# Value bias added at the value evacuation; value evacuation and the split of the projected queries moved to other engines

A Trainium2 kernel in raw Bass, reviewed for correctness before it was run.

## The reference

~~~python
import numpy as np
import jax
import jax.numpy as jnp
def _softmax(x, axis=-1):
    return jax.nn.softmax(x, axis=axis)
def _gelu(x):
    return jax.nn.gelu(x, approximate=True)
def _silu(x):
    return jax.nn.silu(x)
def _sigmoid(x):
    return jax.nn.sigmoid(x)
def _layernorm(x, axis=-1, eps=1e-05):
    m = jnp.mean(x, axis=axis, keepdims=True)
    v = jnp.var(x, axis=axis, keepdims=True)
    return (x - m) / jnp.sqrt(v + eps)
def _scatter_add(tgt, idx, src, axis=0):
    return tgt.at[idx].add(src)
def _segment_sum(src, seg, n):
    return jax.ops.segment_sum(src, seg, n)
kernel_name = 'mk_prb_d1_jaxref_r8_a4a056'
def setup_inputs(seed: int=0):
    np.random.seed(seed)
    _w = jnp.asarray
    def _L0_attn_setup():
        import math
        import jax, jax.numpy as jnp
        import numpy as np
        NUM_HEADS = 16
        D_MODEL = 128
        D_HEAD = 64
        D_SEQ = 256
        NUM_LAYERS = 24
        BATCH = 2
        key = jax.random.key(seed)
        ks = jax.random.split(key, 10)
        s = math.sqrt(0.02)
        residual = jax.random.normal(ks[0], (BATCH, D_SEQ, D_MODEL), dtype=jnp.float32)
        W_Q = jax.random.normal(ks[1], (NUM_HEADS, D_MODEL, D_HEAD), dtype=jnp.float32) * s
        W_K = jax.random.normal(ks[2], (NUM_HEADS, D_MODEL, D_HEAD), dtype=jnp.float32) * s
        W_V = jax.random.normal(ks[3], (NUM_HEADS, D_MODEL, D_HEAD), dtype=jnp.float32) * s
        W_O = jax.random.normal(ks[4], (NUM_HEADS * D_HEAD, D_MODEL), dtype=jnp.float32) * s
        W_O = W_O / math.sqrt(NUM_LAYERS)
        b_Q = jax.random.normal(ks[5], (NUM_HEADS, D_HEAD), dtype=jnp.float32) * s
        b_K = jax.random.normal(ks[6], (NUM_HEADS, D_HEAD), dtype=jnp.float32) * s
        b_V = jax.random.normal(ks[7], (NUM_HEADS, D_HEAD), dtype=jnp.float32) * s
        b_O = jax.random.normal(ks[8], (D_MODEL,), dtype=jnp.float32) * s
        return dict(residual=residual, W_Q=W_Q, W_K=W_K, W_V=W_V, W_O=W_O, b_Q=b_Q, b_K=b_K, b_V=b_V, b_O=b_O)
    _L0_attn_in = _L0_attn_setup()
    def _L0_ffn_setup():
        import jax, jax.numpy as jnp
        import numpy as np
        D_MODEL = 128
        DEPTH = 8
        M = 2 ** DEPTH
        N_INTERNAL = M - 1
        B, T = (8, 512)
        def _leaf_probs(gate):
            BT = gate.shape[0]
            lp = jnp.ones((BT, M), dtype=gate.dtype)
            for level in range(DEPTH):
                n = 2 ** level
                half = M // (2 * n)
                g = gate[:, n - 1:2 * n - 1]
                f = jnp.stack([1.0 - g, g], axis=-1)
                f = jnp.broadcast_to(f[..., None], (BT, n, 2, half))
                lp = lp * f.reshape(BT, M)
            return lp
        key = jax.random.key(seed)
        ks = jax.random.split(key, 7)
        x = jax.random.normal(ks[0], (B, T, D_MODEL), dtype=jnp.float32)
        Wq = jax.random.normal(ks[1], (D_MODEL, D_MODEL), dtype=jnp.float32) * 0.02
        routers = jax.random.normal(ks[2], (N_INTERNAL, D_MODEL), dtype=jnp.float32) * 0.02
        leaf_keys = jax.random.normal(ks[3], (M, D_MODEL), dtype=jnp.float32) * 0.02
        leaf_values = jax.random.normal(ks[4], (M, D_MODEL), dtype=jnp.float32) * 0.02
        Wout_w = jax.random.normal(ks[5], (D_MODEL, D_MODEL), dtype=jnp.float32) * 0.02
        Wout_b = jax.random.normal(ks[6], (D_MODEL,), dtype=jnp.float32) * 0.02
        return {'x': x, 'Wq': Wq, 'routers': routers, 'leaf_keys': leaf_keys, 'leaf_values': leaf_values, 'Wout_w': Wout_w, 'Wout_b': Wout_b}
    _L0_ffn_in = _L0_ffn_setup()
    _d = {'L0_attn_residual': _L0_attn_in['residual'], 'L0_attn_W_Q': _L0_attn_in['W_Q'], 'L0_attn_W_K': _L0_attn_in['W_K'], 'L0_attn_W_V': _L0_attn_in['W_V'], 'L0_attn_W_O': _L0_attn_in['W_O'], 'L0_attn_b_Q': _L0_attn_in['b_Q'], 'L0_attn_b_K': _L0_attn_in['b_K'], 'L0_attn_b_V': _L0_attn_in['b_V'], 'L0_attn_b_O': _L0_attn_in['b_O'], 'L0_ffn_Wq': _L0_ffn_in['Wq'], 'L0_ffn_routers': _L0_ffn_in['routers'], 'L0_ffn_leaf_keys': _L0_ffn_in['leaf_keys'], 'L0_ffn_leaf_values': _L0_ffn_in['leaf_values'], 'L0_ffn_Wout_w': _L0_ffn_in['Wout_w'], 'L0_ffn_Wout_b': _L0_ffn_in['Wout_b']}
    _x0 = _d['L0_attn_residual']
    _d['L0_attn_residual'] = jax.random.normal(jax.random.fold_in(jax.random.key(seed), 1), (32, 256, 128), dtype=_x0.dtype)
    del _x0
    return _d
def reference(L0_attn_residual, L0_attn_W_Q, L0_attn_W_K, L0_attn_W_V, L0_attn_W_O, L0_attn_b_Q, L0_attn_b_K, L0_attn_b_V, L0_attn_b_O, L0_ffn_Wq, L0_ffn_routers, L0_ffn_leaf_keys, L0_ffn_leaf_values, L0_ffn_Wout_w, L0_ffn_Wout_b):
    def _L0_attn_ref(residual, W_Q, W_K, W_V, W_O, b_Q, b_K, b_V, b_O):
        import math
        import jax, jax.numpy as jnp
        import numpy as np
        NUM_HEADS = 16
        D_MODEL = 128
        D_HEAD = 64
        D_SEQ = 256
        NUM_LAYERS = 24
        BATCH = 2
        Q = jnp.einsum('hmd,bsm->bshd', W_Q, residual) + b_Q
        K = jnp.einsum('hmd,bsm->bshd', W_K, residual) + b_K
        V = jnp.einsum('hmd,bsm->bshd', W_V, residual) + b_V
        QK = jnp.einsum('bqhd,bkhd->bhqk', Q, K)
        seq = residual.shape[1]
        causal = jnp.triu(jnp.ones((seq, seq), dtype=bool), k=1)
        QK_masked = jnp.where(causal, -jnp.inf, QK)
        soft = jax.nn.softmax(QK_masked / math.sqrt(D_HEAD), axis=-1)
        attn = jnp.einsum('bhqk,bkhd->bqhd', soft, V)
        multi_head = attn.reshape(attn.shape[0], attn.shape[1], NUM_HEADS * D_HEAD)
        return jnp.einsum('em,bqe->bqm', W_O, multi_head) + b_O
    def _L0_ffn_ref(x, Wq, routers, leaf_keys, leaf_values, Wout_w, Wout_b):
        import jax, jax.numpy as jnp
        import numpy as np
        D_MODEL = 128
        DEPTH = 8
        M = 2 ** DEPTH
        N_INTERNAL = M - 1
        B, T = (8, 512)
        def _leaf_probs(gate):
            BT = gate.shape[0]
            lp = jnp.ones((BT, M), dtype=gate.dtype)
            for level in range(DEPTH):
                n = 2 ** level
                half = M // (2 * n)
                g = gate[:, n - 1:2 * n - 1]
                f = jnp.stack([1.0 - g, g], axis=-1)
                f = jnp.broadcast_to(f[..., None], (BT, n, 2, half))
                lp = lp * f.reshape(BT, M)
            return lp
        Bv, Tv, d = x.shape
        q = jnp.einsum('btd,ed->bte', x, Wq)
        q_flat = q.reshape(Bv * Tv, d)
        gate = jax.nn.sigmoid(q_flat @ routers.T)
        leaf_prob = _leaf_probs(gate)
        ret = (leaf_prob @ leaf_values).reshape(Bv, Tv, d)
        return jnp.einsum('btd,ed->bte', ret, Wout_w) + Wout_b
    x = L0_attn_residual
    xn = _layernorm(x, axis=-1)
    x = x + _L0_attn_ref(xn, L0_attn_W_Q, L0_attn_W_K, L0_attn_W_V, L0_attn_W_O, L0_attn_b_Q, L0_attn_b_K, L0_attn_b_V, L0_attn_b_O) + _L0_ffn_ref(xn, L0_ffn_Wq, L0_ffn_routers, L0_ffn_leaf_keys, L0_ffn_leaf_values, L0_ffn_Wout_w, L0_ffn_Wout_b)
    return x
_drawn_inputs = setup_inputs
def setup_inputs(seed=0):
    import zlib
    import numpy as np
    out = dict(_drawn_inputs(seed))
    spreads = {}
    factors = {'L0_attn_b_K': 8.0,
     'L0_ffn_Wq': 8.0,
     'L0_ffn_routers': 8.0,
     'L0_ffn_leaf_values': 8.0,
     'L0_ffn_Wout_w': 8.0,
     'L0_ffn_Wout_b': 3.337}
    for name, (base, spread) in spreads.items():
        noise = np.random.default_rng([zlib.crc32(name.encode()), seed]).standard_normal(out[name].shape)
        drawn = base * np.exp(spread * noise) if base else spread * noise
        out[name] = jnp.asarray(drawn.astype(out[name].dtype))
    for name, factor in factors.items():
        out[name] = (out[name] * factor).astype(out[name].dtype)
    return out
~~~

## The kernel before

This version passed the check below.

Parts that the change does not touch are left out, as marked.

~~~python
import concourse.bass as bass
from concourse import mybir
from contextlib import ExitStack
def attention_and_tree_ffn(nc, x, wq_t, wk_t, wv, wo, bq_t, bk_t, bv_by_pair, bo, ffn_wq, routers_t,
                           leaf_values_t, wout_t, wout_b, out):
    f32 = mybir.dt.float32
    f32r = mybir.dt.float32r
    ALU = mybir.AluOpType
    ACT = mybir.ActivationFunctionType
    BATCH, SEQ, DM = x.shape
    HEADS, _, DH = wv.shape
    P = 128
    QT = SEQ // P
    PAIRS = HEADS // 2
    E = HEADS * DH
    NODES = routers_t.shape[1]
    LEAVES = NODES + 1
    DEPTH = LEAVES.bit_length() - 1
    LC = LEAVES // P
    SCALE = float(DH) ** -0.5
    EPS = 1e-5
    BLOCKS = 3 * P
    MASKED = -3.0e38
    VH = 512
    VQ = QT * E // VH
    PBUF = 4
    SLOTS = BATCH * PAIRS
    LOOP = 2 * PAIRS
    FIRST, START = -2, PAIRS
    TURNS = (SLOTS - START) // LOOP
    END = START + TURNS * LOOP
    T_LAG, V_LAG, O_LAG = 2, 4, 5
    SUM_SLOT = O_LAG - 1
    LAST = SLOTS + SUM_SLOT + 1
    TWOS = PAIRS // 2
    x_v = x.rearrange("b (t p) m -> b p t m", p=P)
    out_v = out.rearrange("b (t p) m -> b p t m", p=P)
    with ExitStack() as ctx:
        def sb(name, shape, dt=f32):
            return ctx.enter_context(nc.sbuf_tensor(name, shape, dt))
        def bank(name):
            return ctx.enter_context(nc.psum_tensor(name, [P, 512], f32))
        def sem(name):
            return ctx.enter_context(nc.semaphore(name))
        wqt = sb("wqt", [P, PAIRS, DM])
        wkt = sb("wkt", [P, PAIRS, DM])
        wv_f = sb("wv_f", [DM, E])
        wo_f = sb("wo_f", [P, PAIRS, DM])
        bqt = sb("bqt", [P, PAIRS])
        bkt = sb("bkt", [P, PAIRS])
        bv_t = sb("bv_t", [P, PAIRS])
        bv_wide = sb("bv_wide", [P, PAIRS, P])
        bo_b = sb("bo_b", [P, DM])
        wb_b = sb("wb_b", [P, DM])
        fwq = sb("fwq", [DM, DM])
        rt = sb("rt", [DM, LEAVES])
        lvt = sb("lvt", [DM, LEAVES])
        wot = sb("wot", [DM, DM])
# ... lines 59 to 65 left out
        wo_lo = sb("wo_lo", [P, PAIRS, DM], f32r)
        lw = sb("lw", [P, LC, DM])
        lw_hi = sb("lw_hi", [P, LC, DM], f32r)
        lw_lo = sb("lw_lo", [P, LC, DM], f32r)
# ... lines 70 to 134 left out
        rw_rounded = sem("rw_rounded")
        rw_split = sem("rw_split")
        wv_rounded = sem("wv_rounded")
        wv_split = sem("wv_split")
        wo_rounded = sem("wo_rounded")
        wo_split = sem("wo_split")
        bv_laid = sem("bv_laid")
        bvo_made = sem("bvo_made")
        lw_made = sem("lw_made")
        lw_kept = sem("lw_kept")
        lw_rounded = sem("lw_rounded")
        lw_split = sem("lw_split")
        out_bias_made = sem("out_bias_made")
        waits_over = sem("waits_over")
        x_in = [sem("x_in0"), sem("x_in1")]
# ... lines 150 to 198 left out
        def run(eng, slot):
# ... lines 200 to 204 left out
            for g in range(END, LAST + 1):
                slot(g, None)
        def is_pair(g):
            return 0 <= g < SLOTS
        def is_row(b):
# ... lines 210 to 212 left out
        def _(sp):
            def load(dst, src, s):
                sp.dma_start(dst, src).then_inc(s, 16)
            def load_x(b, turn):
# ... lines 217 to 220 left out
            def store(b, turn):
                wait(sp, out_made, b + 1, turn, 2)
                row = b if turn is None else turn * 2 + b
                sp.dma_start(out_v[bass.ds(row, 1)].rearrange("b p t m -> (b p) t m"), res[b % 2][:])\
                    .then_inc(stored[b % 2], 16)
            load_x(0, None)
            for i in range(2):
                half = slice(i * PAIRS // 2, (i + 1) * PAIRS // 2)
                load(wqt[:, half, :], wq_t[:, half, :], loaded_qk[i])
                load(wkt[:, half, :], wk_t[:, half, :], loaded_qk[i])
                if i == 0:
                    load(bqt[:], bq_t, loaded_biases)
                    load(bkt[:], bk_t, loaded_biases)
            load(fwq[:], ffn_wq, loaded_ffn)
            load(rt[:, 0:NODES], routers_t, loaded_ffn)
            load(wv_f[:].rearrange("m (h d) -> m h d", h=HEADS), wv.rearrange("h m d -> m h d"), loaded_v)
            load_x(1, None)
            load(lvt[:], leaf_values_t, loaded_leaves)
            load(wot[:], wout_t, loaded_leaves)
            load(wo_f[:], wo.rearrange("(c p) m -> p c m", p=P), loaded_out)
            load(bv_t[:], bv_by_pair, loaded_out)
            load(bo_b[:], bo[None, :].to_broadcast([P, DM]), loaded_out)
            load(wb_b[:], wout_b[None, :].to_broadcast([P, DM]), loaded_out)
            load_x(2, None)
            turns = (BATCH - 4) // 2
            with sp.Fori(0, turns) as turn:
                for b in range(2):
                    load_x(b + 3, turn)
                    store(b, turn)
            for b in range(2 * turns, BATCH):
                if b + 3 < BATCH:
                    load_x(b + 3, None)
                store(b, None)
            for i in range(2):
                sp.wait_ge(stored[i], 16 * BATCH // 2)
        a_banks = [ps_s[0], ps_s[1], ps_p[0], ps_p[1]]
        AH = 512 // DM
        def a_heads(n):
            first = n // 2 * 2 * AH + n % 2
            return slice(first, first + 2 * AH - 1, 2)
        def v_bank(b):
            return ps_w if b == 0 else ps_x
        @block.tensor
        def _(pe):
# ... lines 265 to 277 left out
            def make_query_bias():
                pe.wait_ge(by_head_made, 1)
                pe.wait_ge(loaded_qk[1], 2 * 16)
                for n in range(PAIRS):
                    last = nc.tensor.matmul(ps_o[:, 2 * n:2 * n + 2], wkt[:, n, :], by_head[:, 0, n, :],
                                            start=True, stop=True)
                last.then_inc(biases_made, 1)
            def make_key_bias():
                pe.wait_ge(biases_kept, 1)
                for n in range(PAIRS):
                    nc.tensor.matmul(ps_o[:, 2 * n:2 * n + 2], wqt[:, n, :], by_head[:, 1, n, :],
                                     start=True, stop=True)
                nc.tensor.matmul(ps_o[:, HEADS:2 * HEADS], ones[:],
                                 by_head[:, 2, :, :].rearrange("p n h -> p (n h)"), start=True, stop=True)\
                    .then_inc(biases_made, 1)
            def make_rw():
                pe.wait_ge(const_set, 1)
                pe.wait_ge(loaded_ffn, 2 * 16)
                nc.tensor.matmul(ps_w[:, 0:LEAVES], fwq[:], rt[:], start=True, stop=True).then_inc(rw_made, 1)
            def make_bvo():
                pe.wait_ge(bv_laid, 1)
                for n in range(PAIRS):
                    last = nc.tensor.matmul(ps_x[:, LC * DM:(LC + 1) * DM], bv_wide[:, n, :], wo_f[:, n, :],
                                            start=(n == 0), stop=(n == PAIRS - 1))
                last.then_inc(bvo_made, 1)
            def make_lw():
                pe.wait_ge(loaded_leaves, 2 * 16)
                pe.wait_ge(tanh_made, 1)
                for c in range(LC):
                    last = nc.tensor.matmul(ps_x[:, c * DM:(c + 1) * DM], lvt[:, c * P:(c + 1) * P], wot[:],
                                            start=True, stop=True)
                last.then_inc(lw_made, 1)
            def transpose_probabilities(g, turn):
                wait(pe, p_scaled, g + 1, turn, LOOP)
                for h in range(2):
                    wait(pe, pt_kept[h], g, turn, LOOP)
                    for n in range(BLOCKS // P):
                        last = nc.tensor.transpose(ps_p[h][:, n * P:(n + 1) * P],
                                                   p_sb[g % PBUF][:, h, n * P:(n + 1) * P], ident[:])
                    last.then_inc(pt_done[h], 1)
            def scores(g, turn):
                wait(pe, t_split, g + 1, turn, LOOP)
                i, b = g % 2, g // PAIRS % 2
                for h in range(2):
                    wait(pe, exp_done[h], g, turn, LOOP)
                    nc.tensor.matmul(ps_s[h][:, 0:P], t_sb[i][:, h, 0:P], xt_f[b][:, 0:P], start=True, stop=True)
                    split_product(ps_s[h][:, P:BLOCKS], t_hi[i][:, h, :], t_lo[i][:, h, :],
                                  xt_hi[b][:], xt_lo[b][:]).then_inc(s_done[h], 1)
            def project(g, turn):
                b, n = g // PAIRS, g % PAIRS
# ... lines 328 to 337 left out
            def attend(g, turn):
                b, n = g // PAIRS, g % PAIRS
                if n == 0:
                    wait(pe, v_kept, VQ * (b + 1), turn, 2 * VQ)
                for h in range(2):
                    wait(pe, pt_kept[h], g + 2, turn, LOOP)
                wait(pe, at_split, g // 2, turn, LOOP // 2)
                for j in range(2):
                    for k, (lo, hi, q) in enumerate(((0, 2 * P, 0), (2 * P, 3 * P, P))):
                        for h in range(2):
                            col = (2 * (n + j) + h) * DH
                            last = nc.tensor.matmul(ps_o[h * DH:(h + 1) * DH, j * SEQ + q:(j + 1) * SEQ],
# ... lines 350 to 352 left out
                                                    skip_group_check=True)
                last.then_inc(pv_done, 1)
            def project_out(g, turn):
                b, n, i = g // PAIRS, g % PAIRS, g // 2 % 2
# ... lines 357 to 374 left out
            def gate_logits(b, turn):
# ... lines 376 to 378 left out
                else:
                    wait(pe, v_kept, VQ * (b + 1), turn, 2 * VQ)
                for t in range(QT):
                    q = slice(t * P, (t + 1) * P)
# ... lines 383 to 385 left out
            def transpose_leaves(b, turn):
                wait(pe, leaf_made, b + 1, turn, 2)
                wait(pe, tanh_made, min(b + 2, BATCH), turn, 2)
                for c in range(LC):
                    for t in range(QT):
# ... lines 391 to 393 left out
            def leaves_out(b, turn):
                if b == 0:
                    pe.wait_ge(lw_split, 1)
                wait(pe, leaft_split, b + 1, turn, 2)
                for c in range(LC):
                    for w, leaf in ((lw_hi, leaf_hi), (lw_lo, leaf_hi), (lw_hi, leaf_lo)):
                        last = nc.tensor.matmul(ps_w[:, 0:SEQ], w[:, c, :], leaf[:, c, :], start=False, stop=False,
                                                skip_group_check=True)
                last.then_inc(leaves_done, 1)
            def transpose_x(b, turn):
                wait(pe, xn_made, b + 1, turn, 2)
                wait(pe, leaft_kept, b - 1, turn, 2)
                if b == 1:
                    pe.wait_ge(lw_kept, 1)
                    pe.wait_ge(out_bias_made, 1)
                for t in range(QT):
                    last = nc.tensor.transpose(ps_x[:, t * P:(t + 1) * P], xn[:, t, :], ident[:])
                last.then_inc(xt_done, 1)
            def row_bias(b, turn):
                wait(pe, xt_split, b + 1, turn, 2)
                if b == 0:
                    pe.wait_ge(biases_kept, 2)
                for t in range(QT):
                    last = nc.tensor.matmul(ps_x[:, t * HEADS:(t + 1) * HEADS], xt_f[b % 2][:, t * P:(t + 1) * P],
                                            kbias_f[:], start=True, stop=True)
                last.then_inc(row_done, 1)
            def values(b, j, turn):
                wait(pe, row_kept, b + 1, turn, 2)
                wait(pe, v_kept, VQ * b + j, turn, 2 * VQ)
                t, c = j // (E // VH), j % (E // VH)
                q = slice(t * P, (t + 1) * P)
                if b == 0 and j == 0:
                    pe.wait_ge(wv_split, 1)
                split_product(v_bank(b)[:], xt_hi[b % 2][:, q], xt_lo[b % 2][:, q], wv_hi[:, c * VH:(c + 1) * VH],
                              wv_lo[:, c * VH:(c + 1) * VH]).then_inc(v_done, 1)
            def slot(g, turn):
                b, n = g // PAIRS, g % PAIRS
# ... lines 431 to 436 left out
                if g == FIRST:
                    make_key_bias()
                    make_rw()
                    row_bias(0, None)
                if g == 0:
                    make_a(1)
# ... lines 443 to 448 left out
                if n == 3 and is_row(b + 1):
                    row_bias(b + 1, turn)
                if n >= VQ and 0 < b + 1 < BATCH:
                    values(b + 1, n - VQ, turn)
                if g == 1:
                    make_lw()
                    make_bvo()
                if 0 <= g < VQ:
                    values(0, g, None)
                if (g - V_LAG) % 2 == 0 and is_pair(g - V_LAG):
                    attend(g - V_LAG, turn)
                if n == 3 and is_row(b - 1):
                    leaves_out(b - 1, turn)
                if (g - O_LAG) % 2 == 0 and is_pair(g - O_LAG):
                    project_out(g - O_LAG, turn)
                if n == SUM_SLOT and is_row(b - 1):
                    transpose_out(b - 1, turn)
            make_a(0)
            pe.wait_ge(ident_made, 1)
            transpose_x(0, None)
            make_query_bias()
            run(pe, slot)
        @block.vector
        def _(dve):
            V = nc.vector
# ... lines 474 to 482 left out
            def split_a(n):
                h = a_heads(n)
                dve.wait_ge(a_rounded, n + 1)
                V.tensor_tensor(a_lo[:, h, :], a_banks[n][:].rearrange("p (h m) -> p h m", m=DM),
                                a_hi[:, h, :].bitcast(f32), ALU.subtract)\
                    .then_inc(a_split, 1)
            def keep_query_bias():
# ... lines 490 to 494 left out
                for t in range(QT):
                    last = V.tensor_copy(bqbk_sum[:, t, :], ps_o[:, HEADS:2 * HEADS])
                last.then_inc(biases_kept, 1)
            def split_weights(hi, lo, exact, rounded, split):
                dve.wait_ge(rounded, 1)
                V.tensor_tensor(lo, exact, hi.bitcast(f32), ALU.subtract).then_inc(split, 1)
            def lay_bv():
                dve.wait_ge(loaded_out, 4 * 16)
                V.tensor_copy(bv_wide[:], bv_t[:, :, None].to_broadcast([P, PAIRS, P])).then_inc(bv_laid, 1)
            def sum_out_bias():
                dve.wait_ge(bvo_made, 1)
                dve.wait_ge(lw_kept, 1)
                V.tensor_tensor(out_bias[:], ps_x[:, LC * DM:(LC + 1) * DM], bo_b[:], ALU.add)\
                    .then_inc(out_bias_made, 1)
                dve.wait_ge(out_bias_made, 1)
                V.tensor_tensor(out_bias[:], out_bias[:], wb_b[:], ALU.add).then_inc(out_bias_made, 1)
            def split_out_weights():
                split_weights(wo_hi[:], wo_lo[:], wo_f[:], wo_rounded, wo_split)
            def keep_transposed(g, turn):
                wait(dve, pt_done[0], g + 1, turn, LOOP)
                wait(dve, pv_done, g // 2 - 1, turn, LOOP // 2)
                V.tensor_copy(pt_sb[g % PBUF][:, 0, :], ps_p[0][:, 0:BLOCKS]).then_inc(pt_kept[0], 1)
            def invert_totals(g, turn):
                wait(dve, exp_done[0], g + 1, turn, LOOP)
                wait(dve, exp_done[1], g + 1, turn, LOOP)
                wait(dve, p_scaled, g - 1, turn, LOOP)
                V.reciprocal(inv[g % 2][:], total[g % 2][:]).then_inc(inv_made, 1)
            def mask_and_shift(g, turn):
# ... lines 523 to 530 left out
                def take_shift(h):
                    dve.wait_ge(top_made, count(2 * g + h + 1, turn, 2 * LOOP))
                    V.scalar_tensor_tensor(shift[i][:, h, :], top[i][:, h, :], -SCALE,
                                           row_d[b % 2][:, :, 2 * n + h], ALU.mult, ALU.add)\
                        .then_inc(shift_made, 1)
                wait(dve, s_done[0], g + 1, turn, LOOP)
                dve.sem_inc(waits_over, 1)
                mask_rows(0, 0)
                mask_rows(0, 1).then_inc(top_made, 1)
                wait(dve, s_done[1], g + 1, turn, LOOP)
                dve.sem_inc(waits_over, 1)
                mask_rows(1, 0)
                take_shift(0)
                mask_rows(1, 1).then_inc(top_made, 1)
                if is_pair(g + 1):
                    split_projected(g + 1, turn)
                take_shift(1)
            def round_projected(g, turn):
                i = g % 2
                wait(dve, t_kept, g + 1, turn, LOOP)
                wait(dve, s_done[1], g - 1, turn, LOOP)
                V.tensor_copy(t_hi[i][:], t_sb[i][:, :, P:SEQ]).then_inc(t_rounded, 1)
            def split_projected(g, turn):
                i = g % 2
                wait(dve, t_rounded, g + 1, turn, LOOP)
                V.tensor_tensor(t_lo[i][:], t_sb[i][:, :, P:SEQ], t_hi[i][:].bitcast(f32), ALU.subtract)\
                    .then_inc(t_split, 1)
            def row_stats(b, turn):
                wait(dve, x_in[b % 2], 16 * (b // 2 + 1), turn, 16)
                wait(dve, xn_made, b, turn, 2)
                for t in range(QT):
                    last = V.bn_stats(stats[:, t, :], xin[b % 2][:, t, :])
                last.then_inc(half_stats, 1)
# ... lines 564 to 576 left out
            def keep_xt(b, turn):
                i = b % 2
                wait(dve, xt_done, b + 1, turn, 2)
                wait(dve, s_done[1], PAIRS * (b - 1), turn, LOOP)
                V.tensor_copy(xt_f[i][:], ps_x[:, 0:SEQ]).then_inc(xt_kept, 1)
                wait(dve, xt_kept, 2 * b + 1, turn, 4)
                V.tensor_copy(xt_hi[i][:], xt_f[i][:]).then_inc(xt_kept, 1)
                wait(dve, xt_kept, 2 * b + 2, turn, 4)
                V.tensor_tensor(xt_lo[i][:], xt_f[i][:], xt_hi[i][:].bitcast(f32), ALU.subtract)\
                    .then_inc(xt_split, 1)
            def keep_row_bias(b, turn):
                i = b % 2
                wait(dve, row_done, b + 1, turn, 2)
                if b >= 2:
                    wait(dve, shift_made, 2 * PAIRS * (b - 1), turn, 2 * LOOP)
                V.tensor_tensor(row_b[:], ps_x[:, 0:QT * HEADS].rearrange("p (t h) -> p t h", t=QT),
                                bqbk_sum[:], ALU.add).then_inc(row_kept, 1)
                wait(dve, row_kept, b + 1, turn, 2)
                V.tensor_scalar(row_bs[:], row_b[:], SCALE, None, ALU.mult).then_inc(row_scaled, 1)
                wait(dve, row_scaled, 2 * b + 1, turn, 4)
                V.scalar_tensor_tensor(row_d[i][:], row_b[:], -SCALE, row_bs[:], ALU.mult, ALU.add)\
                    .then_inc(row_scaled, 1)
            def split_attended(g, turn):
                i = g // 2 % 2
                wait(dve, at_rounded, g // 2 + 1, turn, LOOP // 2)
                wait(dve, wo_done, g // 2 - 1, turn, LOOP // 2)
                V.tensor_tensor(at_lo[i][:].rearrange("p j q -> p (j q)"), ps_o[:],
                                at_hi[i][:].bitcast(f32).rearrange("p j q -> p (j q)"), ALU.subtract)\
                    .then_inc(at_split, 1)
            def round_leaves(b, turn):
# ... lines 607 to 609 left out
            def split_leaves(b, turn):
                wait(dve, leaft_rounded, b + 1, turn, 2)
                V.tensor_tensor(leaf_lo[:], leaf_t[:], leaf_hi[:].bitcast(f32), ALU.subtract)\
                    .then_inc(leaft_split, 1)
            def finish(b, turn):
                wait(dve, out_done, b + 1, turn, 2)
                wait(dve, res_made, b + 1, turn, 2)
                r = res[b % 2][:].rearrange("p t m -> p (t m)")
                V.tensor_tensor(r, ps_w[:, 0:QT * DM], r, ALU.add).then_inc(out_made, 1)
            def slot(g, turn):
                b, n = g // PAIRS, g % PAIRS
                if is_pair(g - 1):
                    invert_totals(g - 1, turn)
                if is_pair(g + 1):
                    round_projected(g + 1, turn)
                if n == SUM_SLOT + 1 and is_row(b - 1):
                    finish(b - 1, turn)
                if is_pair(g):
                    mask_and_shift(g, turn)
                elif is_pair(g + 1):
                    split_projected(g + 1, turn)
                if (g - O_LAG) % 2 == 0 and is_pair(g - O_LAG):
                    split_attended(g - O_LAG, turn)
                if is_pair(g - T_LAG):
                    keep_transposed(g - T_LAG, turn)
                if n == 0 and is_row(b + 1):
                    row_stats(b + 1, turn)
# ... lines 637 to 640 left out
                if n == 2 and is_row(b + 1):
                    keep_xt(b + 1, turn)
                if n == 2 and is_row(b - 1):
                    split_leaves(b - 1, turn)
                if n == 3 and is_row(b + 1):
                    keep_row_bias(b + 1, turn)
                if g == 0:
                    lay_bv()
                if g == 1:
                    split_a(2)
                    split_a(3)
                    sum_out_bias()
                if g == 2:
                    dve.wait_ge(lw_kept, 1)
                    V.tensor_copy(lw_hi[:], lw[:]).then_inc(lw_rounded, 1)
                    split_weights(lw_hi[:], lw_lo[:], lw[:], lw_rounded, lw_split)
                if g == 3:
                    split_out_weights()
            V.memset(rt[:, NODES:LEAVES], 0.0)
            V.memset(ones[:], 1.0).then_inc(const_set, 1)
            row_stats(0, None)
            lay_biases_by_head()
            normalize(0, None)
            keep_xt(0, None)
            split_a(0)
            split_a(1)
            keep_query_bias()
            split_weights(wv_hi[:], wv_lo[:], wv_f[:], wv_rounded, wv_split)
            keep_key_bias()
            keep_row_bias(0, None)
            split_weights(rw_hi[:], rw_lo[:], ps_w[:, 0:LEAVES], rw_rounded, rw_split)
            dve.wait_ge(mask_made, 1)
            run(dve, slot)
        @block.scalar
        def _(act):
            A = nc.scalar
            def round_a(n):
                h = a_heads(n)
                act.wait_ge(a_made, n + 1)
                A.activation(a_hi[:, h, :], a_banks[n][:].rearrange("p (h m) -> p h m", m=DM), ACT.Copy)\
                    .then_inc(a_rounded, 1)
            def round_rw():
                act.wait_ge(rw_made, 1)
                A.activation(rw_hi[:], ps_w[:, 0:LEAVES], ACT.Copy).then_inc(rw_rounded, 1)
            def keep_lw():
                act.wait_ge(lw_made, 1)
                A.activation(lw[:].rearrange("p c m -> p (c m)"), ps_x[:, 0:LC * DM], ACT.Copy,
                             scale=float(0.5 ** DEPTH)).then_inc(lw_kept, 1)
            def round_out_weights():
                act.wait_ge(loaded_out, 4 * 16)
                A.activation(wo_hi[:], wo_f[:], ACT.Copy).then_inc(wo_rounded, 1)
            def keep_transposed(g, h, turn):
                wait(act, pt_done[h], g + 1, turn, LOOP)
                wait(act, pv_done, g // 2 - 1, turn, LOOP // 2)
                A.activation(pt_sb[g % PBUF][:, h, :], ps_p[h][:, 0:BLOCKS], ACT.Copy).then_inc(pt_kept[h], 1)
            def exponentials(g, turn):
                i = g % 2
                wait(act, pt_done[1], g - PBUF + 1, turn, LOOP)
                wait(act, inv_made, g - 1, turn, LOOP)
                for h in range(2):
                    act.wait_ge(shift_made, count(2 * g + h + 1, turn, 2 * LOOP))
                    for t, (lo, hi) in enumerate(((0, P), (P, BLOCKS))):
                        last = A.activation(p_sb[g % PBUF][:, h, lo:hi], ps_s[h][:, lo:hi], ACT.Exp,
# ... lines 704 to 706 left out
            def keep_projected(g, turn):
                n = g % PAIRS
                wait(act, t_done, g + 1, turn, LOOP)
                wait(act, s_done[1], g - 1, turn, LOOP)
                for h in range(2):
                    last = A.activation(t_sb[g % 2][:, h, :], ps_t[:, h * SEQ:(h + 1) * SEQ], ACT.Identity,
                                        bias=qbias[:, 2 * n + h:2 * n + h + 1])
                last.then_inc(t_kept, 1)
            def keep_values(b, j, turn):
                t, c = j // (E // VH), j % (E // VH)
                wait(act, v_done, VQ * b + j + 1, turn, 2 * VQ)
                wait(act, pv_done, TWOS * (b - 1), turn, 2 * TWOS)
                A.activation(v_sb[b % 2][:, t, c * VH:(c + 1) * VH], v_bank(b)[:], ACT.Copy).then_inc(v_kept, 1)
            def round_attended(g, turn):
                wait(act, pv_done, g // 2 + 1, turn, LOOP // 2)
                wait(act, wo_done, g // 2 - 1, turn, LOOP // 2)
                A.activation(at_hi[g // 2 % 2][:].rearrange("p j q -> p (j q)"), ps_o[:], ACT.Copy)\
                    .then_inc(at_rounded, 1)
            def keep_sum(b, turn):
                wait(act, wo_done, TWOS * (b + 1), turn, 2 * TWOS)
                wait(act, out_done, b, turn, 2)
                A.activation(sum_t[:], ps_w[:, 0:SEQ], ACT.Copy).then_inc(sum_kept, 1)
            def gates(b, turn):
                wait(act, logits_done, b + 1, turn, 2)
                wait(act, branch_made, b, turn, 2)
                A.activation(th[:].rearrange("p t n -> p (t n)"), ps_x[:], ACT.Tanh, scale=0.5)\
                    .then_inc(tanh_made, 1)
            def keep_leaves(b, turn):
                wait(act, leaft_done, b + 1, turn, 2)
                wait(act, leaft_split, b, turn, 2)
                A.activation(leaf_t[:].rearrange("p c q -> p (c q)"), ps_x[:], ACT.Copy).then_inc(leaft_kept, 1)
            def slot(g, turn):
                b, n = g // PAIRS, g % PAIRS
                if n == SUM_SLOT and is_row(b - 1):
                    keep_sum(b - 1, turn)
                if is_pair(g):
                    exponentials(g, turn)
                if g == FIRST + 1:
                    round_rw()
                if is_pair(g + 2):
                    keep_projected(g + 2, turn)
                if is_pair(g - T_LAG):
                    keep_transposed(g - T_LAG, 1, turn)
                if n >= VQ and 0 < b + 1 < BATCH:
                    keep_values(b + 1, n - VQ, turn)
                if 0 <= g < VQ:
                    keep_values(0, g, None)
                if (g - V_LAG) % 2 == 0 and is_pair(g - V_LAG):
                    round_attended(g - V_LAG, turn)
                if n == 0 and is_row(b):
                    gates(b, turn)
                if n == 1 and is_row(b - 1):
                    keep_leaves(b - 1, turn)
# ... lines 760 to 762 left out
                if g == 2:
                    round_out_weights()
                if g == 1:
                    keep_lw()
            round_a(0)
            round_a(1)
            act.wait_ge(loaded_v, 16)
            A.activation(wv_hi[:], wv_f[:], ACT.Copy).then_inc(wv_rounded, 1)
            act.wait_ge(biases_kept, 1)
            run(act, slot)
        @block.gpsimd
        def _(pool):
            G = nc.gpsimd
# ... lines 776 to 778 left out
            G.memset(by_head[:], 0.0).then_inc(zeros_set, 1)
            pool.wait_ge(const_set, 2)
            G.affine_select(out=ident[:], in_=ident[:], compare_op=ALU.not_equal, fill=1.0, base=0,
                            pattern=[[-1, P]], channel_multiplier=1).then_inc(ident_made, 1)
            def make_mask():
                G.memset(mask[:], 0.0).then_inc(zeros_set, 1)
                pool.wait_ge(zeros_set, 2)
                G.affine_select(out=mask[:, 0:P], in_=mask[:, 0:P], compare_op=ALU.is_ge, fill=MASKED, base=0,
                                pattern=[[-1, P]], channel_multiplier=1)
# ... lines 788 to 790 left out
            def scale_probabilities(g, turn):
                wait(pool, inv_made, g + 1, turn, LOOP)
                p, r = p_sb[g % PBUF], inv[g % 2]
                for t, (lo, hi) in enumerate(((0, P), (P, BLOCKS))):
                    last = G.tensor_tensor(p[:, :, lo:hi], p[:, :, lo:hi],
                                           r[:, :, t:t + 1].to_broadcast([P, 2, hi - lo]), ALU.mult)
                last.then_inc(p_scaled, 1)
            def reciprocal_deviation(b, turn):
                wait(pool, stats_made, b + 1, turn, 2)
                wait(pool, xn_made, b, turn, 2)
                G.tensor_tensor(var_eps[:], mv[:, :, 1], eps[:], ALU.add).then_inc(var_made, 1)
                wait(pool, var_made, b + 1, turn, 2)
                G.tensor_tensor(rstd[:], var_eps[:], minus_half[:], ALU.pow).then_inc(rstd_made, 1)
            def branches(b, turn):
                wait(pool, tanh_made, b + 1, turn, 2)
                one = ones[:, 0:1, None].to_broadcast([P, QT, LEAVES])
                G.tensor_tensor(branch[:, :, :, 0], one, th[:], ALU.subtract)
                G.tensor_tensor(branch[:, :, :, 1], one, th[:], ALU.add).then_inc(branch_made, 1)
            def tree_levels(b, levels, turn):
                for level in levels:
                    n = 2 ** level
                    if level == 1:
                        wait(pool, branch_made, b + 1, turn, 2)
                        parent = branch[:, :, 0, :]
                        wait(pool, leaft_done, b, turn, 2)
                    else:
                        parent = prob[level % 2][:, :, 0:n]
                        pool.wait_ge(level_made, count((DEPTH - 2) * b + level - 1, turn, 2 * (DEPTH - 2)))
                    last = G.tensor_tensor(
                        prob[(level + 1) % 2][:, :, 0:2 * n].rearrange("p t (n c) -> p t n c", c=2),
                        parent[:, :, :, None].to_broadcast([P, QT, n, 2]),
                        branch[:, :, n - 1:2 * n - 1, :], ALU.mult)
                    if level < DEPTH - 1:
                        last.then_inc(level_made, 1)
                    else:
                        last.then_inc(leaf_made, 1)
            def residual(b, turn):
                wait(pool, x_in[b % 2], 16 * (b // 2 + 1), turn, 16)
                wait(pool, xn_made, b + 1, turn, 2)
                if b == 0:
                    pool.wait_ge(out_bias_made, 2)
                wait(pool, stored[b % 2], 16 * (b // 2), turn, 16)
                G.tensor_tensor(res[b % 2][:], xin[b % 2][:],
                                out_bias[:, None, :].to_broadcast([P, QT, DM]), ALU.add).then_inc(res_made, 1)
            def slot(g, turn):
                b, n = g // PAIRS, g % PAIRS
                if is_pair(g - 1):
                    scale_probabilities(g - 1, turn)
                if n == 0 and is_row(b + 1):
                    reciprocal_deviation(b + 1, turn)
                if n == 1 and is_row(b):
                    branches(b, turn)
                if n == 2 and is_row(b):
                    tree_levels(b, range(1, 5), turn)
                if n == 3 and is_row(b):
                    tree_levels(b, range(5, DEPTH), turn)
                if g == 4:
                    residual(0, None)
                if n == 7 and 0 < b + 1 < BATCH:
                    residual(b + 1, turn)
            reciprocal_deviation(0, None)
            make_mask()
            run(pool, slot)
def kernel(**inputs):
    import numpy as np
    import concourse.bacc as bacc
    from concourse.bass_utils import run_bass_kernel_spmd
    def given(name):
        return np.asarray(inputs[name])
    def by_pairs(w):
        heads, model, dims = w.shape
        return w.transpose(0, 2, 1).reshape(heads // 2, 2 * dims, model).transpose(1, 0, 2)
    def bias_by_pairs(b):
        heads, dims = b.shape
        return b.reshape(heads // 2, 2 * dims).T
    laid_out = {
        "x": given("L0_attn_residual"),
        "wq_t": by_pairs(given("L0_attn_W_Q")),
        "wk_t": by_pairs(given("L0_attn_W_K")),
        "wv": given("L0_attn_W_V"),
        "wo": given("L0_attn_W_O"),
        "bq_t": bias_by_pairs(given("L0_attn_b_Q")),
        "bk_t": bias_by_pairs(given("L0_attn_b_K")),
        "bv_by_pair": bias_by_pairs(given("L0_attn_b_V")),
        "bo": given("L0_attn_b_O"),
        "ffn_wq": given("L0_ffn_Wq"),
        "routers_t": given("L0_ffn_routers").T,
        "leaf_values_t": given("L0_ffn_leaf_values").T,
        "wout_t": given("L0_ffn_Wout_w").T,
        "wout_b": given("L0_ffn_Wout_b"),
    }
    nc = bacc.Bacc("TRN2", target_bir_lowering=False, num_devices=1)
    arrays, args = {}, []
    for name, a in laid_out.items():
        a = np.ascontiguousarray(a)
        arrays[f"in_{name}"] = a
        args.append(nc.dram_tensor(f"in_{name}", a.shape, mybir.dt.from_np(a.dtype), kind="ExternalInput").ap())
    out = nc.dram_tensor("out", laid_out["x"].shape, mybir.dt.float32, kind="ExternalOutput").ap()
# ... lines 889 to 892 left out
~~~

## The change

The value bias is loaded once, broadcast over the partitions, and added to V as it leaves PSUM. This replaces multiplying the bias by W_O in eight extra matmuls and folding the result into the output bias. The evacuation becomes a VectorE `tensor_tensor` add instead of a ScalarE copy, which relieves ScalarE. To make room on VectorE, the low-part split of the projected queries moves to GpSimd, where each slot runs it after the probability scaling.

~~~diff
--- before.py
+++ after.py
@@ -1,8 +1,8 @@
 import concourse.bass as bass
 from concourse import mybir
 from contextlib import ExitStack
-def attention_and_tree_ffn(nc, x, wq_t, wk_t, wv, wo, bq_t, bk_t, bv_by_pair, bo, ffn_wq, routers_t,
+def attention_and_tree_ffn(nc, x, wq_t, wk_t, wv, wo, bq_t, bk_t, bv, bo, ffn_wq, routers_t,
                            leaf_values_t, wout_t, wout_b, out):
     f32 = mybir.dt.float32
     f32r = mybir.dt.float32r
     ALU = mybir.AluOpType
@@ -47,10 +47,9 @@
         wv_f = sb("wv_f", [DM, E])
         wo_f = sb("wo_f", [P, PAIRS, DM])
         bqt = sb("bqt", [P, PAIRS])
         bkt = sb("bkt", [P, PAIRS])
-        bv_t = sb("bv_t", [P, PAIRS])
-        bv_wide = sb("bv_wide", [P, PAIRS, P])
+        bv_b = sb("bv_b", [P, E])
         bo_b = sb("bo_b", [P, DM])
         wb_b = sb("wb_b", [P, DM])
         fwq = sb("fwq", [DM, DM])
         rt = sb("rt", [DM, LEAVES])
@@ -137,10 +136,8 @@
         wv_rounded = sem("wv_rounded")
         wv_split = sem("wv_split")
         wo_rounded = sem("wo_rounded")
         wo_split = sem("wo_split")
-        bv_laid = sem("bv_laid")
-        bvo_made = sem("bvo_made")
         lw_made = sem("lw_made")
         lw_kept = sem("lw_kept")
         lw_rounded = sem("lw_rounded")
         lw_split = sem("lw_split")
@@ -233,13 +230,13 @@
                     load(bkt[:], bk_t, loaded_biases)
             load(fwq[:], ffn_wq, loaded_ffn)
             load(rt[:, 0:NODES], routers_t, loaded_ffn)
             load(wv_f[:].rearrange("m (h d) -> m h d", h=HEADS), wv.rearrange("h m d -> m h d"), loaded_v)
+            load(bv_b[:], bv.rearrange("h d -> (h d)")[None, :].to_broadcast([P, E]), loaded_v)
             load_x(1, None)
             load(lvt[:], leaf_values_t, loaded_leaves)
             load(wot[:], wout_t, loaded_leaves)
             load(wo_f[:], wo.rearrange("(c p) m -> p c m", p=P), loaded_out)
-            load(bv_t[:], bv_by_pair, loaded_out)
             load(bo_b[:], bo[None, :].to_broadcast([P, DM]), loaded_out)
             load(wb_b[:], wout_b[None, :].to_broadcast([P, DM]), loaded_out)
             load_x(2, None)
             turns = (BATCH - 4) // 2
@@ -293,14 +290,8 @@
             def make_rw():
                 pe.wait_ge(const_set, 1)
                 pe.wait_ge(loaded_ffn, 2 * 16)
                 nc.tensor.matmul(ps_w[:, 0:LEAVES], fwq[:], rt[:], start=True, stop=True).then_inc(rw_made, 1)
-            def make_bvo():
-                pe.wait_ge(bv_laid, 1)
-                for n in range(PAIRS):
-                    last = nc.tensor.matmul(ps_x[:, LC * DM:(LC + 1) * DM], bv_wide[:, n, :], wo_f[:, n, :],
-                                            start=(n == 0), stop=(n == PAIRS - 1))
-                last.then_inc(bvo_made, 1)
             def make_lw():
                 pe.wait_ge(loaded_leaves, 2 * 16)
                 pe.wait_ge(tanh_made, 1)
                 for c in range(LC):
@@ -404,9 +395,8 @@
                 wait(pe, xn_made, b + 1, turn, 2)
                 wait(pe, leaft_kept, b - 1, turn, 2)
                 if b == 1:
                     pe.wait_ge(lw_kept, 1)
-                    pe.wait_ge(out_bias_made, 1)
                 for t in range(QT):
                     last = nc.tensor.transpose(ps_x[:, t * P:(t + 1) * P], xn[:, t, :], ident[:])
                 last.then_inc(xt_done, 1)
             def row_bias(b, turn):
@@ -451,9 +441,8 @@
                 if n >= VQ and 0 < b + 1 < BATCH:
                     values(b + 1, n - VQ, turn)
                 if g == 1:
                     make_lw()
-                    make_bvo()
                 if 0 <= g < VQ:
                     values(0, g, None)
                 if (g - V_LAG) % 2 == 0 and is_pair(g - V_LAG):
                     attend(g - V_LAG, turn)
@@ -497,20 +486,12 @@
                 last.then_inc(biases_kept, 1)
             def split_weights(hi, lo, exact, rounded, split):
                 dve.wait_ge(rounded, 1)
                 V.tensor_tensor(lo, exact, hi.bitcast(f32), ALU.subtract).then_inc(split, 1)
-            def lay_bv():
-                dve.wait_ge(loaded_out, 4 * 16)
-                V.tensor_copy(bv_wide[:], bv_t[:, :, None].to_broadcast([P, PAIRS, P])).then_inc(bv_laid, 1)
-            def sum_out_bias():
-                dve.wait_ge(bvo_made, 1)
-                dve.wait_ge(lw_kept, 1)
-                V.tensor_tensor(out_bias[:], ps_x[:, LC * DM:(LC + 1) * DM], bo_b[:], ALU.add)\
-                    .then_inc(out_bias_made, 1)
-                dve.wait_ge(out_bias_made, 1)
-                V.tensor_tensor(out_bias[:], out_bias[:], wb_b[:], ALU.add).then_inc(out_bias_made, 1)
             def split_out_weights():
                 split_weights(wo_hi[:], wo_lo[:], wo_f[:], wo_rounded, wo_split)
+                dve.wait_ge(loaded_out, 3 * 16)
+                V.tensor_tensor(out_bias[:], bo_b[:], wb_b[:], ALU.add).then_inc(out_bias_made, 1)
             def keep_transposed(g, turn):
                 wait(dve, pt_done[0], g + 1, turn, LOOP)
                 wait(dve, pv_done, g // 2 - 1, turn, LOOP // 2)
                 V.tensor_copy(pt_sb[g % PBUF][:, 0, :], ps_p[0][:, 0:BLOCKS]).then_inc(pt_kept[0], 1)
@@ -541,21 +522,14 @@
                 dve.sem_inc(waits_over, 1)
                 mask_rows(1, 0)
                 take_shift(0)
                 mask_rows(1, 1).then_inc(top_made, 1)
-                if is_pair(g + 1):
-                    split_projected(g + 1, turn)
                 take_shift(1)
             def round_projected(g, turn):
                 i = g % 2
                 wait(dve, t_kept, g + 1, turn, LOOP)
                 wait(dve, s_done[1], g - 1, turn, LOOP)
                 V.tensor_copy(t_hi[i][:], t_sb[i][:, :, P:SEQ]).then_inc(t_rounded, 1)
-            def split_projected(g, turn):
-                i = g % 2
-                wait(dve, t_rounded, g + 1, turn, LOOP)
-                V.tensor_tensor(t_lo[i][:], t_sb[i][:, :, P:SEQ], t_hi[i][:].bitcast(f32), ALU.subtract)\
-                    .then_inc(t_split, 1)
             def row_stats(b, turn):
                 wait(dve, x_in[b % 2], 16 * (b // 2 + 1), turn, 16)
                 wait(dve, xn_made, b, turn, 2)
                 for t in range(QT):
@@ -595,8 +569,14 @@
                 V.tensor_scalar(row_bs[:], row_b[:], SCALE, None, ALU.mult).then_inc(row_scaled, 1)
                 wait(dve, row_scaled, 2 * b + 1, turn, 4)
                 V.scalar_tensor_tensor(row_d[i][:], row_b[:], -SCALE, row_bs[:], ALU.mult, ALU.add)\
                     .then_inc(row_scaled, 1)
+            def keep_values(b, j, turn):
+                t, c = j // (E // VH), j % (E // VH)
+                wait(dve, v_done, VQ * b + j + 1, turn, 2 * VQ)
+                wait(dve, pv_done, TWOS * (b - 1), turn, 2 * TWOS)
+                V.tensor_tensor(v_sb[b % 2][:, t, c * VH:(c + 1) * VH], v_bank(b)[:], bv_b[:, c * VH:(c + 1) * VH],
+                                ALU.add).then_inc(v_kept, 1)
             def split_attended(g, turn):
                 i = g // 2 % 2
                 wait(dve, at_rounded, g // 2 + 1, turn, LOOP // 2)
                 wait(dve, wo_done, g // 2 - 1, turn, LOOP // 2)
@@ -625,10 +605,8 @@
                 if n == SUM_SLOT + 1 and is_row(b - 1):
                     finish(b - 1, turn)
                 if is_pair(g):
                     mask_and_shift(g, turn)
-                elif is_pair(g + 1):
-                    split_projected(g + 1, turn)
                 if (g - O_LAG) % 2 == 0 and is_pair(g - O_LAG):
                     split_attended(g - O_LAG, turn)
                 if is_pair(g - T_LAG):
                     keep_transposed(g - T_LAG, turn)
@@ -643,20 +621,21 @@
                 if n == 2 and is_row(b - 1):
                     split_leaves(b - 1, turn)
                 if n == 3 and is_row(b + 1):
                     keep_row_bias(b + 1, turn)
-                if g == 0:
-                    lay_bv()
+                if n >= VQ and 0 < b + 1 < BATCH:
+                    keep_values(b + 1, n - VQ, turn)
                 if g == 1:
                     split_a(2)
                     split_a(3)
-                    sum_out_bias()
                 if g == 2:
                     dve.wait_ge(lw_kept, 1)
                     V.tensor_copy(lw_hi[:], lw[:]).then_inc(lw_rounded, 1)
                     split_weights(lw_hi[:], lw_lo[:], lw[:], lw_rounded, lw_split)
                 if g == 3:
                     split_out_weights()
+                if 0 <= g < VQ:
+                    keep_values(0, g, None)
             V.memset(rt[:, NODES:LEAVES], 0.0)
             V.memset(ones[:], 1.0).then_inc(const_set, 1)
             row_stats(0, None)
             lay_biases_by_head()
@@ -686,9 +665,9 @@
                 act.wait_ge(lw_made, 1)
                 A.activation(lw[:].rearrange("p c m -> p (c m)"), ps_x[:, 0:LC * DM], ACT.Copy,
                              scale=float(0.5 ** DEPTH)).then_inc(lw_kept, 1)
             def round_out_weights():
-                act.wait_ge(loaded_out, 4 * 16)
+                act.wait_ge(loaded_out, 3 * 16)
                 A.activation(wo_hi[:], wo_f[:], ACT.Copy).then_inc(wo_rounded, 1)
             def keep_transposed(g, h, turn):
                 wait(act, pt_done[h], g + 1, turn, LOOP)
                 wait(act, pv_done, g // 2 - 1, turn, LOOP // 2)
@@ -711,13 +690,8 @@
                 for h in range(2):
                     last = A.activation(t_sb[g % 2][:, h, :], ps_t[:, h * SEQ:(h + 1) * SEQ], ACT.Identity,
                                         bias=qbias[:, 2 * n + h:2 * n + h + 1])
                 last.then_inc(t_kept, 1)
-            def keep_values(b, j, turn):
-                t, c = j // (E // VH), j % (E // VH)
-                wait(act, v_done, VQ * b + j + 1, turn, 2 * VQ)
-                wait(act, pv_done, TWOS * (b - 1), turn, 2 * TWOS)
-                A.activation(v_sb[b % 2][:, t, c * VH:(c + 1) * VH], v_bank(b)[:], ACT.Copy).then_inc(v_kept, 1)
             def round_attended(g, turn):
                 wait(act, pv_done, g // 2 + 1, turn, LOOP // 2)
                 wait(act, wo_done, g // 2 - 1, turn, LOOP // 2)
                 A.activation(at_hi[g // 2 % 2][:].rearrange("p j q -> p (j q)"), ps_o[:], ACT.Copy)\
@@ -746,12 +720,8 @@
                 if is_pair(g + 2):
                     keep_projected(g + 2, turn)
                 if is_pair(g - T_LAG):
                     keep_transposed(g - T_LAG, 1, turn)
-                if n >= VQ and 0 < b + 1 < BATCH:
-                    keep_values(b + 1, n - VQ, turn)
-                if 0 <= g < VQ:
-                    keep_values(0, g, None)
                 if (g - V_LAG) % 2 == 0 and is_pair(g - V_LAG):
                     round_attended(g - V_LAG, turn)
                 if n == 0 and is_row(b):
                     gates(b, turn)
@@ -765,9 +735,9 @@
                 if g == 1:
                     keep_lw()
             round_a(0)
             round_a(1)
-            act.wait_ge(loaded_v, 16)
+            act.wait_ge(loaded_v, 2 * 16)
             A.activation(wv_hi[:], wv_f[:], ACT.Copy).then_inc(wv_rounded, 1)
             act.wait_ge(biases_kept, 1)
             run(act, slot)
         @block.gpsimd
@@ -794,8 +764,14 @@
                 for t, (lo, hi) in enumerate(((0, P), (P, BLOCKS))):
                     last = G.tensor_tensor(p[:, :, lo:hi], p[:, :, lo:hi],
                                            r[:, :, t:t + 1].to_broadcast([P, 2, hi - lo]), ALU.mult)
                 last.then_inc(p_scaled, 1)
+            def split_projected(g, turn):
+                i = g % 2
+                wait(pool, t_rounded, g + 1, turn, LOOP)
+                wait(pool, s_done[1], g - 1, turn, LOOP)
+                G.tensor_tensor(t_lo[i][:], t_sb[i][:, :, P:SEQ], t_hi[i][:].bitcast(f32), ALU.subtract)\
+                    .then_inc(t_split, 1)
             def reciprocal_deviation(b, turn):
                 wait(pool, stats_made, b + 1, turn, 2)
                 wait(pool, xn_made, b, turn, 2)
                 G.tensor_tensor(var_eps[:], mv[:, :, 1], eps[:], ALU.add).then_inc(var_made, 1)
@@ -827,16 +803,18 @@
             def residual(b, turn):
                 wait(pool, x_in[b % 2], 16 * (b // 2 + 1), turn, 16)
                 wait(pool, xn_made, b + 1, turn, 2)
                 if b == 0:
-                    pool.wait_ge(out_bias_made, 2)
+                    pool.wait_ge(out_bias_made, 1)
                 wait(pool, stored[b % 2], 16 * (b // 2), turn, 16)
                 G.tensor_tensor(res[b % 2][:], xin[b % 2][:],
                                 out_bias[:, None, :].to_broadcast([P, QT, DM]), ALU.add).then_inc(res_made, 1)
             def slot(g, turn):
                 b, n = g // PAIRS, g % PAIRS
                 if is_pair(g - 1):
                     scale_probabilities(g - 1, turn)
+                if is_pair(g + 1):
+                    split_projected(g + 1, turn)
                 if n == 0 and is_row(b + 1):
                     reciprocal_deviation(b + 1, turn)
                 if n == 1 and is_row(b):
                     branches(b, turn)
@@ -870,9 +848,9 @@
         "wv": given("L0_attn_W_V"),
         "wo": given("L0_attn_W_O"),
         "bq_t": bias_by_pairs(given("L0_attn_b_Q")),
         "bk_t": bias_by_pairs(given("L0_attn_b_K")),
-        "bv_by_pair": bias_by_pairs(given("L0_attn_b_V")),
+        "bv": given("L0_attn_b_V"),
         "bo": given("L0_attn_b_O"),
         "ffn_wq": given("L0_ffn_Wq"),
         "routers_t": given("L0_ffn_routers").T,
         "leaf_values_t": given("L0_ffn_leaf_values").T,
~~~

## The check

The check is the build for the chip, then a run in the instruction-level simulator with its race detector on. The run must end, and the outputs must be finite and agree with the reference within bounds. The ways it can end:

A. it passes
B. a data race: two accesses to the same memory (SBUF, PSUM or DRAM) that nothing orders, a PSUM bank conflict among them
C. a semaphore race: a wait that different increments can meet, or an increment or clear that is not ordered with a wait and can change what the wait sees
D. deadlock or hang: instructions wait on each other for ever, whether the build finds the cycle, the simulator stops, or the run times out
E. NaN or inf turns up in an output or on the way
F. wrong values: finite, but they differ from the reference by more than the check allows
G. a read of memory that was never written or still holds another tile's data, or an access out of bounds
H. the build refuses the kernel: no space, an operand or instruction that the hardware rules do not allow, or a check of the builder such as low-precision accumulation
I. the chip stops the program with an error

## The review, before the run

Numbers used: PAIRS 8, VQ 4, SLOTS 256, LOOP 16, START 8, END 248.

**`t_lo`, `t_hi`, `t_sb`: split now on Pool.**
- RAW: Pool waits `t_rounded` ≥ g+1. VectorE raises it after its own wait on `t_kept`, so both `t_sb` and `t_hi` are covered.
- WAR on `t_lo[i]`: the new `wait(pool, s_done[1], g - 1, turn, LOOP)` means `scores(g-2)` has finished, the last reader of that parity.
- WAR on `t_hi` and `t_sb` against Pool's reads: `round_projected(g)` and `keep_projected(g)` both wait `s_done[1]` ≥ g-1. `scores(g-2)` waited `t_split` ≥ g-1, which Pool raises only after reading.
- Counts: Pool runs `split_projected(g+1)` in slots -1 to 254, giving 256 increments and 16 per loop trip. The VectorE copies, including the `elif` for slot -1, are gone, so `t_split` has one producer.
- Operands are all SBUF. The Trainium skill's PSUM page bars GpSimd from PSUM, and none is touched.

**Deadlock through Pool.** In slot g, Pool first needs `inv_made` ≥ g, which VectorE raises at the start of slot g from the exponentials of g-1. It then needs `round_projected(g+1)`, also early in VectorE's slot g.
- The consumer, `scores(g+1)`, also needs `exp_done` ≥ g+1, so nothing loops back.
- `residual(0)` in slot 4 needs `out_bias_made`, raised in VectorE slot 3 after `wo_rounded` from ScalarE slot 2.
- `branches(0)` in slot 1 needs `tanh_made` from ScalarE slot 0.

**Value evacuation on VectorE.** `values(b+1, j)` runs in PE slot 8b+4+j and waits `v_kept` ≥ 4(b+1)+j, raised by the end of VectorE's previous slot.
- `keep_values` waits `v_done`, raised in the same PE slot by work that needs nothing later from VectorE.
- For row 0, `values(0, g)` and `keep_values(0, g)` pair up in slots 0 to 3. `attend(0)` in slot 4 waits `v_kept` ≥ 4.
- Loop counts: row 2, j=0 waits `v_done` ≥ 9 on turn 0, after 8 from the prologue, with a step of 8 per trip.
- `v_sb` reuse keeps its `pv_done` ≥ 4(b-1) wait.

**PSUM banks.**
- Before `values`, `ps_x` is guarded by `row_kept`. Afterwards `gate_logits` waits for all of the row's `v_kept`.
- Row 0 uses `ps_w`. `project_out(0)` in slot 5 follows `attend(0)`, which waited for row 0's evacuation.
- The add has one PSUM and one SBUF tensor input, within the skill's limit for VectorE.

**Dropped waits.** `transpose_x(1)` loses `out_bias_made`, which guarded the removed `make_bvo` columns of `ps_x`. `lw_kept` still guards the `make_lw` columns. `split_a(2)` and `split_a(3)` still read `ps_p` in VectorE slot 1. Their order against the first probability transposes never came from the dropped wait or from `t_split`, whose relevant increment preceded those reads.

VectorE loses a wait on its own `t_rounded`. `take_shift` still waits on `top_made` twice per slot, so its same-engine dependencies remain ordered.

**DMA counts.**
- `loaded_v` has two loads and ScalarE waits 32. VectorE has no direct wait for `bv_b`, but its prologue waits `wv_rounded`, raised after ScalarE saw 32.
- `loaded_out` has three loads, and both waits are 48. `out_bias_made` rises once and Pool waits 1.

**Layout and numerics.** `bv_b` columns are h·64+d, as in `wv_f`. The host dictionary order matches the signature. Softmax rows sum to one, so adding the bias to V equals the old folded form. `bv_b` costs 4 KiB per partition, replacing `bv_wide` of the same size.

**Least trusted place.** `G.tensor_tensor(t_lo[i][:], ...)` appears to be the first GpSimd instruction here writing a float32r tile (the declaration is not shown). VectorE did the same subtract, and nothing shown forbids it on Pool, so only a builder rule could object.

A 82%, B 5%, C 1%, D 4%, E 1%, F 2%, G 1%, H 4%, I 0%.
Forecast: A

## The result

The version passed the check.

## Which parts matter

Each of these was run through the same check:

- the change without its part at lines 690 to 769 (from `act.wait_ge(loaded_out, 4 * 16)`) of the kernel before: failed with a semaphore race ("SemaphoreRace: Activation (I-2809) waits for semaphore $104 loaded_v >= 16, which can be met by SP (I-61) (incremented it to 16) and also by SP (I-62) (incremented it to 32): on hardware the wait may pass after either.")

## Why

It passes because every order and count that the moved work relied on is rebuilt on its new engine or covered by a wait that was already there. The one run with a part left out decides a single place.

**`loaded_v`, decided by the run.** The semaphore now counts two loads, `wv_f` and `bv_b`, so `act.wait_ge(loaded_v, 2 * 16)` is met only when both have landed. With the ScalarE part left out, the wait stayed at 16. The tool refused it because either load can supply the first 16. VectorE never waits on `loaded_v` itself. Its prologue waits `wv_rounded`, which ScalarE raises after seeing 32, so `bv_b` has landed before any `keep_values`.

The same left-out part also kept a `loaded_out` wait of 64 against three loads (48), and a second `keep_values` raising `v_kept`. The tool stopped at `loaded_v`, so those two were not run separately.

**What `t_split` used to carry.** Before, VectorE raised `t_split` for pair g+1 inside `mask_and_shift(g)`, after all four `mask_rows` calls and before `take_shift(1)`. `scores(g+1)` therefore waited, as a side effect, for work on `ps_s` of pair g. Now Pool raises it after `t_rounded`, which VectorE sets before the masking of g begins.

What still protects `ps_s` is `wait(pe, exp_done[h], g, turn, LOOP)`. `exponentials(g)` waits for `shift_made` at 2g+h+1. `take_shift(h)` raises that after the mask rows of half h, having waited for `top_made`. The next scores cannot overwrite the bank early. Without that wait, moving the split would leave the masking of `ps_s` unordered in the printed code; the reads by `exponentials` depended on it before the move too (not run).

**The `t` tiles.** Pool waits for `t_rounded`, which follows `t_kept`, so both operands are ready. `round_projected` already waited `s_done[1]` at g-1, so Pool's own `s_done[1]` wait repeats an order that `t_rounded` brings. Dropping it would probably do no harm (not run). In the other direction, `scores` of pair g-2 waited for that pair's `t_split`, so Pool's reads end before the tiles are written again. Pool increments `t_split` in slots -1 to 254: 256 times, and 16 per trip of the loop. Keeping the VectorE split as well would have doubled it (not run).

**Value evacuation.** `values(b, j)` waits `v_kept` at 4b+j, and `keep_values` waits `v_done` at 4b+j+1, in matching slots on PE and VectorE. Each count has one producer. `v_sb` keeps its `pv_done` guard against readers two rows back.

**`ps_x` and the output bias.** The columns of `make_bvo` are gone, so of its two extra waits for row 1 `transpose_x(1)` keeps `lw_kept` alone. `out_bias_made` rises once, and `residual(0)` waits for 1. A wait left at 2 would have stopped Pool, and with it `p_scaled` and `t_split` (not run).

**Progress.** In slot g Pool needs `inv_made` and `t_rounded`, both raised by VectorE before `mask_and_shift(g)`. The scores that VectorE awaits there need a `t_split` from Pool's slot g-1. Each of these waits points backwards, so they close no cycle.

**Numbers.** The probabilities are scaled by `inv` before `attend`, so each row sums to one up to rounding. Adding the bias to V therefore equals adding its projection through W_O.

The evidence does not show what orders `split_a(2)` and `split_a(3)` against the first transposes into `ps_p`. It also does not separate the merits of the VectorE and Pool parts. The pass covers them only together.

## On a chip

The pass does not measure whether moving the split to GpSimd gains time; the SBUF page says VectorE with two SBUF inputs and a GpSimd instruction that reads SBUF exclude each other, so `split_projected` may stall against VectorE work. That GpSimd rounds into `t_lo` (presumably float32r, like `wo_lo`; its declaration is left out) on a chip exactly as VectorE did rests on nothing shown.

## The review in hindsight

The forecast was right. The step that a run bears on is the DMA count: two loads on `loaded_v`, a wait of 32, and VectorE covered through `wv_rounded`. The run with the ScalarE part left out confirms that this count is load-bearing.

There is one real gap. The section on the `t` tiles asked what protects `t_lo`, `t_hi` and `t_sb`, and checked counts and operand memories. The review did not ask whether `t_split`, while VectorE raised it, also ordered the masking of `ps_s` before the next `scores`. The `exp_done[h]` wait in `scores`, followed back through `shift_made` and `top_made`, closes that question in printed code, apart from the left-out lines that raise `exp_done` and make up `mask_rows`, but the review used `exp_done` only to look for a deadlock.

On `split_a(2)` and `split_a(3)` it said which waits did not order them and left unsaid which did.

## What to carry to other kernels

When a second load is added to a semaphore, check every wait on it against the new total, or give the load its own semaphore: the run with a wait of 16 against two loads failed as a semaphore race, since either load could meet it. The DMA page gives the reason: completions are not in issue order, and an intermediate value does not tell which bytes have landed. When an increment moves to another engine, list what the old engine had finished before it, not only the tiles it names, and find the wait that now orders each of those.
